# A change to a kernel

A Trainium2 kernel in raw Bass. Each change is traced through the code before it is run; then its result is given, and at the end why.

## The inputs

From the reference program:

~~~python
kernel_name = 'mk_flamingo_gated_d2_seqx_r8_46d71f'
~~~

The reference program's inputs, by name, type and shape:

~~~text
x: float32 [8, 100, 256]
ctx_512: float32 [8, 1444, 64]
g_xattn: float32 [2]
g_ffn: float32 [2]
L0_xattn_Wq: float32 [256, 256]
L0_xattn_Wkv_expand: float32 [512, 64]
L0_xattn_Wout: float32 [256, 256]
L0_ffn_router_w: float32 [8, 256]
L0_ffn_gate_up_proj: float32 [8, 256, 1024]
L0_ffn_down_proj: float32 [8, 512, 256]
L0_ffn_shared_gate_w: float32 [256, 512]
L0_ffn_shared_up_w: float32 [256, 512]
L0_ffn_shared_down_w: float32 [512, 256]
L1_xattn_Wq: float32 [2048, 256]
L1_xattn_w_kc_q: float32 [16, 128, 192]
L1_xattn_w_kc_kv: float32 [16, 128, 64]
L1_xattn_W_qr: float32 [16, 192, 64]
L1_xattn_W_kr: float32 [16, 64, 64]
L1_xattn_Wo: float32 [256, 2048]
L1_ffn_ln1_w: float32 [256]
L1_ffn_ln2_w: float32 [256]
L1_ffn_Wq: float32 [256, 4096]
L1_ffn_Wk: float32 [256, 512]
L1_ffn_Wv: float32 [256, 512]
L1_ffn_Wo: float32 [4096, 256]
L1_ffn_Wr: float32 [256, 32]
L1_ffn_expert_bias: float32 [32]
L1_ffn_Wg: float32 [32, 256, 128]
L1_ffn_Wu: float32 [32, 256, 128]
L1_ffn_Wd: float32 [32, 128, 256]
L1_ffn_Wsg: float32 [256, 128]
L1_ffn_Wsu: float32 [256, 128]
L1_ffn_Wsd: float32 [128, 256]
~~~

## The kernel

This version passes the check below. Parts that the changes do not touch are left out, as marked.

~~~python
import concourse.bass as bass
from concourse import mybir
from contextlib import ExitStack
fp32 = mybir.dt.float32
fp32r = mybir.dt.float32r
bf16 = mybir.dt.bfloat16
u32 = mybir.dt.uint32
ALU = mybir.AluOpType
ACT = mybir.ActivationFunctionType
AX = mybir.AxisListType
def flamingo(nc, a, out, scratch):
    P = 128
    B, S, D = a["x"].shape
    T = B * S
    NC = D // P
    HALF = T // 2
    HB = B // 2
    SK, DC = a["ctx_512"].shape[1:]
    EPS = 1e-5
    MASKED = -1e30
    HPC = 8
    HD0 = P // HPC
    E0 = a["L0_ffn_gate_up_proj"].shape[0]
    I0 = a["L0_ffn_down_proj"].shape[1]
    SL0 = I0 // P
    H1 = a["L1_xattn_w_kc_q"].shape[0]
    QB = a["L1_xattn_w_kc_q"].shape[2]
    QH = QB // 2
    KT = 12
# ... lines 30 to 35 stand in the diff
    HG = NH2 // G2
    E1 = a["L1_ffn_Wg"].shape[0]
    U0 = B * NC
    SCALE0 = float(HD0) ** -0.5
    SCALE1 = float(P) ** -0.5
    ctx = ExitStack()
    with ctx:
        def sb(name, shape, dt=fp32, stack=ctx):
            return stack.enter_context(nc.sbuf_tensor(name, shape, dt))
        def sem(name):
            return ctx.enter_context(nc.semaphore(name))
        xT = sb("xT", [P, NC, T])
        hT = sb("hT", [P, NC, T])
        xc = sb("xc", [P, NC, T])
        sq = sb("sq", [P, NC, T])
        rstd = sb("rstd", [P, T])
        ident = sb("ident", [P, P])
# ... lines 53 to 65 left out
        PS = ctx.enter_context(nc.psum_tensor("PS", [P, 8, 512], fp32))
        st = ExitStack()
# ... lines 68 to 78 left out
        k0T = sb("k0T", [P, NC, T], stack=st)
        v0 = sb("v0", [S, B, D], stack=st)
# ... lines 81 to 89 stand in the diff
                wf=sb(f"{tag}_wf", [P, 4, 6, P], stack=stack),
# ... lines 91 to 106 left out
        st = ExitStack()
# ... lines 108 to 115 left out
        moe0 = moe_memory("e0", st, True, False)
        st.close()
        st = ExitStack()
# ... lines 119 to 125 stand in the diff
        wqr = sb("wqr", [QH, HI, 2, DC], stack=st2)
        wkr = sb("wkr", [DC, HI, DC], stack=st2)
# ... lines 128 to 131 left out
        wqrT = sb("wqrT", [DC, HI, 2, QH], stack=st2)
        wkrT = sb("wkrT", [DC, HI, 2, DC], stack=st2)
# ... lines 134 to 161 stand in the diff
        h1 = sb("h1", [P, NC, T], stack=st)
        R = sb("R", [P, NC, T], stack=st)
        rope2 = sb("rope2", [P, 4, S], stack=st)
        st2 = ExitStack()
        swap = sb("swap", [P, P], stack=st2)
        kr = sb("kr", [P, G2, T], stack=st2)
# ... lines 168 to 171 left out
        st3 = ExitStack()
        wk2 = sb("wk2", [P, NC, G2 * P], stack=st3)
        wv2 = sb("wv2", [P, NC, G2 * P], stack=st3)
        k2 = sb("k2", [P, G2, T], stack=st3)
# ... lines 176 to 178 left out
        st3 = ExitStack()
        qc2 = sb("qc2", [P, B, HG, S], stack=st3)
# ... lines 181 to 189 stand in the diff
        sc2 = sb("sc2", [S, B, E1], stack=st)
        m82 = sb("m82", [S, B, 8], stack=st)
# ... lines 192 to 197 left out
        moe1 = moe_memory("e1", st, False, True)
        st.close()
        st = ExitStack()
        otok = sb("otok", [S, B, D], stack=st)
        st.close()
        stage = sem("stage")
# ... lines 204 to 209 left out
        p0 = {k: sem(f"l0_{k}") for k in ("q", "qe", "k", "v", "kx", "o", "vz")}
        ATT = ("s", "mx", "sub", "exp", "sum", "rec", "norm", "t", "pte", "pv", "pve")
        at = {k: sem(f"att_{k}") for k in ATT}
# ... lines 213 to 215 left out
        def moe_sems(tag):
            s = {k: sem(f"{tag}_{k}") for k in ("gu", "sg", "act", "ah", "al", "d", "whi", "wlo", "hm", "hh", "hl")}
            s["ld"] = [sem(f"{tag}_ld{i}") for i in range(4)]
            s["sc"] = [sem(f"{tag}_sc{i}") for i in range(2)]
            return s
        ms0, ms1 = moe_sems("m0"), moe_sems("m1")
        ms1["aw"] = sem("m1_aw")
# ... lines 223 to 230 stand in the diff
        block = ctx.enter_context(nc.Block())
        ENG = 5
        def end_stage(eng, turn):
            eng.drain().then_inc(stage, 1)
            eng.wait_ge(stage, turn * ENG)
        ST_TR, ST_N0, ST_PROJ0, ST_ATT0, ST_OUT0, ST_N1, ST_RT0, ST_MOE0, ST_RES0, ST_N2 = range(1, 11)
        NA = H1 // HI
        ST_XA = ST_N2 + 1
        ST_XB = ST_XA + NA
# ... lines 240 to 246 left out
        def toks(b):
            return slice(b * S, (b + 1) * S)
# ... lines 249 to 263 left out
        def _(sp):
# ... lines 265 to 330 left out
            with sp.Fori(0, NA) as it:
# ... lines 332 to 335 left out
                for n in range(2):
                    sp.dma_start(wqr[:, :, n, :], wqr_d[:, hs, n, :]).then_inc(xa["ld"], 16)
                sp.dma_start(wkr[:], wkr_d[:, hs, :]).then_inc(xa["ld"], 16)
                for n in range(2):
                    sp.dma_start(woh[:, :, n, :], wo1[:, hs, n, :]).then_inc(xa["ld"], 16)
# ... lines 341 to 361 stand in the diff
            sp.dma_start(wv2[:], a["L1_ffn_Wv"].rearrange("(c p) n -> p c n", p=P)).then_inc(fs["ldk"], 16)
            sp.dma_start(swap[:], a["swap_halves"]).then_inc(fs["ldk"], 16)
            for n in range(4):
                sp.dma_start(rope2[:, n, :], a["rope_f"][n]).then_inc(fs["tab"], 16)
# ... lines 366 to 399 left out
        def _(pool):
# ... lines 401 to 421 left out
            def normalise(m, n0, u):
# ... lines 423 to 430 stand in the diff
                    pool.wait_ge(at["pv"], u - 3)
                pool.tensor_tensor(kx[:, u % 4], k0T[:, c, None, toks(b)].to_broadcast([P, HPC, S]),
                                   hmask[:, :, None].to_broadcast([P, HPC, S]), ALU.mult).then_inc(p0["kx"], 1)
# ... lines 434 to 471 left out
            with pool.Fori(0, NA) as it:
                for u in range(2 * HI):
# ... lines 474 to 476 left out
                    pool.tensor_tensor(rr[:, u % 2, 0], rp[:, u % 2, 0], rp[:, u % 2, 1], ALU.subtract).then_inc(xa["rr"], 1)
                    pool.tensor_tensor(rr[:, u % 2, 1], rp[:, u % 2, 2], rp[:, u % 2, 3], ALU.add).then_inc(xa["rr"], 1)
                end_stage(pool, it + ST_XA)
# ... lines 480 to 500 stand in the diff
            with pool.Fori(0, G2) as it:
                pool.tensor_copy(vg[:], v2[:, :, bass.ds(it * P, P)]).then_inc(fs["vg"], 1)
# ... lines 503 to 517 left out
        def _(act):
# ... lines 519 to 525 left out
            def norm(t, src):
# ... lines 527 to 543 left out
            for b in range(0, B, 2):
                act.wait_ge(p0["v"], b // 2 + 1)
                act.activation(v0[:, b:b + 2, :], PS[0:S, b // 2, :].rearrange("p (b n) -> p b n", b=2),
                               ACT.Copy)
# ... lines 548 to 572 stand in the diff
            end_stage(act, ST_N1)
# ... lines 574 to 589 left out
            def high_act(m, ms, n, k, first, ready="aw"):
                act.wait_ge(ms[ready], n + 1)
                if not first:
                    act.wait_ge(ms["d"], n - 3)
                act.activation(m["ah"][:, k % 4], m["act"][:, k % 4], ACT.Copy).then_inc(ms["ah"], 1)
            def slices(m, ms, va, count, first, each, turn0, begin=0):
                for j in range(begin, count):
                    v = va + j
                    high_weights(m, ms, v, j % 4, turn0 + j // 4 + 1, first and j < 4, each)
                    for q in range(2):
# ... lines 600 to 606 stand in the diff
                    act.wait_ge(ms0["gu"], (ex - 1) * (2 * SL0))
                act.activation(moe0["hh"][:, slot], moe0["hs"][:], ACT.Copy).then_inc(ms0["hh"], 1)
# ... lines 609 to 615 left out
            moe0_turn(0, True)
# ... lines 617 to 622 stand in the diff
            end_stage(act, ST_N2)
            with act.Fori(0, NA) as it:
# ... lines 625 to 631 left out
                for s in range(2 * HI + 3):
# ... lines 633 to 638 left out
                    if u >= 0:
                        act.wait_ge(xa["qp"], it * (2 * HI) + u + 1)
                        dst = qs[:, (u % 2) * HB:(u % 2) * HB + HB, bass.ds(it * HI + u // 2, 1), :]
                        act.activation(dst[0:DC].rearrange("p b o s -> p (b o) s"),
                                       PS[0:DC, 6 + u % 2, 0:HALF].rearrange("p (b s) -> p b s", s=S), ACT.Copy).then_inc(xa["qhi"], 1)
                        if u >= 2:
                            act.wait_ge(xa["qst"], it * (2 * HI) + u - 1)
# ... lines 646 to 702 stand in the diff
            norm("r0", hT)
# ... lines 704 to 708 left out
            for n in range(2 * G2):
                act.wait_ge(fs["sw"], n + 1)
                act.activation(ksw[:, n // 2, half(n % 2)], PS[:, n, 0:HALF], ACT.Copy).then_inc(fs["swe"], 1)
            for b in range(B):
                act.wait_ge(fs["v"], b + 1)
# ... lines 714 to 732 stand in the diff
            act.wait_ge(ro2["lg"], 1)
            act.activation(sc2[:], PS[0:S, 0, 0:B * E1].rearrange("p (b e) -> p b e", e=E1), ACT.Sigmoid).then_inc(ro2["sig"], 1)
            act.activation(moe1["hh"][:, 0], h1[:], ACT.Copy).then_inc(ms1["hh"], 1)
# ... lines 736 to 740 left out
            with act.Fori(1, E1 // 4) as it:
                slices(moe1, ms1, it * 4, 4, False, 64, it)
# ... lines 743 to 748 stand in the diff
            end_stage(act, ST_FIN)
# ... lines 750 to 754 left out
        def _(dve):
# ... lines 756 to 760 left out
            def norm(t, src, dst, w=None):
# ... lines 762 to 786 left out
            def shift(m, n0, u):
                banks = PS[0:S, 2 * (u % 2):2 * (u % 2) + 2, 0:4 * S].rearrange("p k (h s) -> p k h s", h=4)
# ... lines 789 to 810 stand in the diff
                for c in range(NC):
# ... lines 812 to 849 left out
            def low_act(m, ms, n, k):
                dve.wait_ge(ms["ah"], n + 1)
                dve.tensor_tensor(m["al"][:, k % 4], m["act"][:, k % 4], m["ah"][:, k % 4].bitcast(fp32),
                                  ALU.subtract).then_inc(ms["al"], 1)
            def slices(m, ms, va, count, first, weighted, begin=0):
                for j in range(begin, count):
                    for q in range(2):
# ... lines 857 to 863 stand in the diff
                    dve.wait_ge(ms0["hl"], ex)
                dve.tensor_tensor(moe0["hs"][:], hT[:], moe0["sc"][:, slot:slot + 1, :].to_broadcast([P, NC, T]),
                                  ALU.mult).then_inc(ms0["hm"], 1)
# ... lines 867 to 878 left out
            with dve.Fori(1, E0 // 2 - 1) as it:
# ... lines 880 to 885 stand in the diff
            norm("n2", xT, hT)
            end_stage(dve, ST_N2)
            cosl, sinl, cosh, sinh = (ropeq[:, n, None, :].to_broadcast([QH, HB, S]) for n in range(4))
            with dve.Fori(0, NA) as it:
# ... lines 890 to 898 left out
                for u in range(2 * HI + 2):
                    if u < 2 * HI:
# ... lines 901 to 904 left out
                        lo = PS[0:QH, bl, 0:HALF].rearrange("p (b s) -> p b s", s=S)
                        hi = PS[0:QH, bl + 1, 0:HALF].rearrange("p (b s) -> p b s", s=S)
# ... lines 907 to 912 left out
                    if w >= 0:
                        dve.wait_ge(xa["qlo"], it * (2 * HI) + w + 1)
                        dst = qs[:, (w % 2) * HB:(w % 2) * HB + HB, bass.ds(it * HI + w // 2, 1), :]
                        dve.tensor_tensor(dst[DC:P].rearrange("p b o s -> p (b o) s"),
                                          PS[DC:P, 6 + w % 2, 0:HALF].rearrange("p (b s) -> p b s", s=S),
                                          qlo[DC:P, w % 2].bitcast(fp32).rearrange("p (b s) -> p b s", s=S),
# ... lines 919 to 966 stand in the diff
                    dve.scalar_tensor_tensor(dst, PS[:, c, 0:S], gates[:, 1:2], dst, ALU.mult, ALU.add)
                end_stage(dve, it + ST_XB)
# ... lines 969 to 1025 left out
            dve.tensor_tensor(moe1["hl"][:, 0], h1[:], moe1["hh"][:, 0].bitcast(fp32), ALU.subtract).then_inc(ms1["hl"], 1)
            end_stage(dve, ST_RT1)
            slices(moe1, ms1, 0, 4, True, True)
# ... lines 1029 to 1034 stand in the diff
                    n = 2 * c + h
                    dve.tensor_tensor(R[:, c, half(h)], R[:, c, half(h)], PS[:, 4 + n, 0:HALF], ALU.add).then_inc(fin, 1)
# ... lines 1037 to 1042 left out
        def _(pe):
            mm = pe.matmul
# ... lines 1045 to 1056 left out
            def norm(t, src):
# ... lines 1058 to 1086 left out
            def transpose_unit(m, n0, u):
                pe.wait_ge(at["norm"], n0 + u + 1)
                if u >= 1:
                    pe.wait_ge(at["pte"], n0 + u)
                for h in range(HPC):
                    last = pe.transpose(PS[0:S, 4 + h // 4, (h % 4) * S:(h % 4 + 1) * S], m["P"][:, u % 2, h, :], ident[0:S, 0:S])
                last.then_inc(at["t"], 1)
            def scores0(u):
# ... lines 1095 to 1098 left out
                for k in range(2):
                    bank = PS[0:S, 2 * (u % 2) + k, 0:4 * S]
# ... lines 1101 to 1104 left out
            def values0(u):
                pe.wait_ge(at["pte"], u + 1)
                if u >= 2:
                    pe.wait_ge(at["pve"], u - 1)
                for h in range(HPC):
# ... lines 1110 to 1122 stand in the diff
                    for i in range(NC):
                        last = mm(PS[:, c * 2 + h, 0:HALF], wo0T[:, i, c * P:(c + 1) * P], o0T[:, i, half(h)],
# ... lines 1125 to 1190 left out
            with pe.Fori(0, NA) as it:
# ... lines 1192 to 1214 left out
                for s in range(2 * HI + 2):
# ... lines 1216 to 1232 left out
                    if u >= 0:
# ... lines 1234 to 1237 left out
                        for c in range(2):
                            last = mm(PS[:, 6 + u % 2, 0:HALF], wp[:, u // 2, c, :], rr[:, u % 2, c], start=(c == 0), stop=(c == 1))
# ... lines 1240 to 1247 stand in the diff
                                            kr2[0:n, 4 * g + t].rearrange("p a d -> p (a d)"), ident[0:n, 0:n])
                    last.then_inc(xb["kt"], 1)
                pe.wait_ge(xb["pad"], it * 2 + 2)
# ... lines 1251 to 1297 stand in the diff
                        last = mm(PS[:, c, 0:S], w2x[:, h, c * P:(c + 1) * P], cx[:, h, :], start=(h == 0), stop=(h == H1 - 1))
                    last.then_inc(xb["pr"], 1)
# ... lines 1300 to 1319 left out
            with pe.Fori(0, G2) as it:
# ... lines 1321 to 1342 left out
                def values2(u):
                    pe.wait_ge(at["pte"], it * B + U0 + u + 1)
                    if u >= 1:
                        pe.wait_ge(at["pve"], it * B + U0 + u)
                    for k in range(2):
# ... lines 1348 to 1360 stand in the diff
                    for q in range(2):
                        for h in range(HG):
# ... lines 1363 to 1383 left out
def kernel(**inputs):
# ... lines 1385 to 1391 left out
    B, S, D = inputs["x"].shape
    SK, DC = inputs["ctx_512"].shape[1:]
# ... lines 1394 to 1414 left out
~~~

## The check

Each version is built for the chip and then run in the instruction-level simulator with its race detector on. The run must end, and the outputs must be finite and agree with the reference within bounds. A version can fail by a data race, a semaphore race, a deadlock, NaN or inf, wrong values, a read of memory that it has not written, or a refusal by the build. The simulator fills memory that was never written with NaN and refuses most reads of bytes that still belong to an earlier tile.

## Change 1, to the kernel above

~~~diff
--- before.py
+++ after.py
@@ -30,6 +30,7 @@
     KP = -(-SK // KT)
     KL = SK - (KT - 1) * KP
     SKP = SK + 2
+    HH = DC // 2
     KB = SKP // 3
     NH2 = a["L1_ffn_Wq"].shape[1] // P
     G2 = a["L1_ffn_Wk"].shape[1] // P
@@ -81,9 +82,9 @@
         kx = sb("kx", [P, 4, HPC, S], stack=st)
         vx = sb("vx", [S, 4, HPC * (P + HD0)], stack=st)
         o0T = sb("o0T", [P, NC, T], stack=st)
-        att0 = dict(D=sb("d0", [S, 2, HPC, S], stack=st), P=sb("p0", [S, 2, HPC, S], stack=st),
+        att0 = dict(D=sb("d0", [S, 3, HPC, S], stack=st), P=sb("p0", [S, 2, HPC, S], stack=st),
                     T=sb("pt0", [S, 2, HPC, S], stack=st), mx=sb("mx0", [S, 2, HPC], stack=st),
-                    sm=sb("sm0", [S, 2, HPC], stack=st))
+                    sm=sb("sm0", [S, 3, HPC], stack=st))
         st.close()
         def moe_memory(tag, stack, scaled, weighted):
             m = dict(
@@ -119,7 +120,6 @@
         HI = 4
         w2x = sb("w2x", [P, H1, D], stack=st)
         qs = sb("qs", [P, B, H1, S], fp32r, stack=st)
-        qlo = sb("qlo", [P, 2, HALF], fp32r, stack=st)
         st2 = ExitStack()
         wqh = sb("wqh", [P, HI, D], stack=st2)
         kcq = sb("kcq", [P, HI, QB], stack=st2)
@@ -134,28 +134,31 @@
         wp = sb("wp", [QH, HI, 2, P], stack=st2)
         ropeq = sb("ropeq", [QH, 4, S], stack=st2)
         qhk = sb("qhk", [P, 2, HALF], stack=st2)
+        qlo = sb("qlo", [P, 2, HALF], fp32r, stack=st2)
         rp = sb("rp", [QH, 2, 4, HALF], stack=st2)
         rr = sb("rr", [QH, 2, 2, HALF], stack=st2)
         st2.close()
         st3 = ExitStack()
-        kin = sb("kin", [KP, KT, DC], stack=st3)
-        kcos = sb("kcos", [KP, KT, DC], stack=st3)
-        ksin = sb("ksin", [KP, KT, DC], stack=st3)
-        kt1 = sb("kt1", [KP, KT, DC], stack=st3)
-        kt2 = sb("kt2", [KP, KT, DC], stack=st3)
-        kr2 = sb("kr2", [KP, KT, 2, DC], stack=st3)
+        def key_view(flat, n):
+            return flat[0:KP, n * KT * DC:(n + 1) * KT * DC].rearrange("p (t d) -> p t d", d=DC)
+        kin = key_view(rstd[:], 0)
+        kcos, ksin = (key_view(hT[:].rearrange("p c t -> p (c t)"), n) for n in range(2))
+        cx = xc[:].rearrange("p c t -> p (c t)").rearrange("p (h s) -> p h s", s=S)
+        kr2 = xc[:].rearrange("p c t -> p (c t)")[0:KP, 0:KT * 2 * DC].rearrange("p (t n d) -> p t n d", n=2, d=DC)
         kv2 = sb("kv2", [KP, KT, 2, DC], fp32r, stack=st3)
         kth = sb("kth", [P, SKP], fp32r, stack=st3)
         ktl = sb("ktl", [P, SKP], fp32r, stack=st3)
         qb = sb("qb", [P, H1, S], fp32r, stack=st3)
-        pr = sb("pr", [S, 2, SK], stack=st3)
-        nmx = sb("nmx", [S, 2], stack=st3)
-        sums = sb("sums", [S, 2, 2], stack=st3)
-        rsum = sb("rsum", [S, 2, 2], stack=st3)
-        pf = sb("pf", [KP, 2, 4, S], stack=st3)
-        pth = sb("pth", [KP, KT, 4, S], fp32r, stack=st3)
-        ptl = sb("ptl", [KP, KT, 4, S], fp32r, stack=st3)
-        cx = sb("cx", [P, H1, S], stack=st3)
+        pr_all = sb("pr", [P, 2, SK], stack=st3)
+        pr = [sq[:].rearrange("p c t -> p (c t)")[0:S, 0:SK]] + [pr_all[0:S, n] for n in range(2)]
+        kt1, kt2 = (key_view(pr_all[:].rearrange("p n k -> p (n k)"), n) for n in range(2))
+        mx3 = sb("mx3", [S, 3, 3], stack=st3)
+        nmx = sb("nmx", [S, 3], stack=st3)
+        sums = sb("sums", [S, 3, 3], stack=st3)
+        tsum = sb("tsum", [S, 3], stack=st3)
+        rsum = sb("rsum", [S, 3], stack=st3)
+        pth = sb("pth", [KP, 2, KT, 4, S], fp32r, stack=st3)
+        ptl = sb("ptl", [KP, 2, KT, 4, S], fp32r, stack=st3)
         st3.close()
         st.close()
         st = ExitStack()
@@ -181,9 +184,9 @@
         qs2 = sb("qs2", [P, B, HG, S], stack=st3)
         vg = sb("vg", [S, B, P], stack=st3)
         o2 = sb("o2", [P, HG, B, S], stack=st3)
-        att2 = dict(D=sb("d2", [S, 2, HG, S], stack=st3), P=sb("p2", [S, 2, HG, S], stack=st3),
+        att2 = dict(D=sb("d2", [S, 3, HG, S], stack=st3), P=sb("p2", [S, 2, HG, S], stack=st3),
                     T=sb("pt2", [S, 2, HG, S], stack=st3), mx=sb("mx2", [S, 2, HG], stack=st3),
-                    sm=sb("sm2", [S, 2, HG], stack=st3))
+                    sm=sb("sm2", [S, 3, HG], stack=st3))
         st3.close()
         st2.close()
         lg2 = sb("lg2", [S, B, E1], stack=st)
@@ -223,8 +226,8 @@
         ms0["aw"] = ms0["act"]
         xa = {k: sem(f"xa_{k}") for k in ("ld", "rope", "t", "te", "td", "f", "fe", "fd", "qh", "qhe", "qb", "rp", "rr", "qp",
                                           "qlo", "qhi", "qst")}
-        xb = {k: sem(f"xb_{k}") for k in ("ld", "tab", "z", "k1", "k2", "kr", "kvh", "kvl", "kt", "kth", "ktl", "pad",
-                                          "qb", "s", "mx", "ex", "sum", "rec", "nrm", "t", "pf", "ph", "pl", "pv", "cx", "pr")}
+        xb = {k: sem(f"xb_{k}") for k in ("ld", "tab", "z", "k1", "kr", "kvh", "kvl", "kt", "kth", "ktl", "pad",
+                                          "qb", "s", "m3", "mx", "ex", "sum", "rec", "nrm", "t", "ph", "pl", "pv", "cx", "pr")}
         fs = {k: sem(f"f_{k}") for k in ("ldk", "tab", "k", "sw", "swe", "v", "m",
                                          "ldq", "ldo", "vg", "q", "qc", "o")}
         fin, fo_t, fo_e, stored = sem("fin"), sem("fo_t"), sem("fo_e"), sem("stored")
@@ -341,21 +344,24 @@
                     sp.dma_start(kckv[:, :, n, :], kv_d[:, hs, :]).then_inc(xa["ld"], 16)
                 sp.drain().then_inc(stage, 1)
             sp.wait_ge(stage, (ST_XA + NA - 1) * ENG)
-            def key_tiles(t, d):
-                sp.dma_start(d[:, 0:KT - 1, :], t[0:KP * (KT - 1), :].rearrange("(t p) d -> p t d", p=KP))
             sp.wait_ge(xb["z"], 3)
             for tab, src in ((kcos, a["rope_kcos"]), (ksin, a["rope_ksin"])):
                 sp.dma_start(tab[:, 0:KT - 1, :], src[0:KP * (KT - 1), :].rearrange("(t p) d -> p t d", p=KP)).then_inc(xb["tab"], 16)
                 sp.dma_start(tab[0:KL, KT - 1, :], src[KP * (KT - 1):SK, :]).then_inc(xb["tab"], 16)
-            with sp.Fori(0, B) as it:
-                sp.wait_ge(stage, (it + ST_XB - 1) * ENG)
-                cb = a["ctx_512"][bass.ds(it, 1), :, :]
+            def load_keys(b):
+                cb = a["ctx_512"][bass.ds(b, 1), :, :]
                 sp.dma_start(kin[:, 0:KT - 1, :],
                              cb[:, 0:KP * (KT - 1), :].rearrange("o (t p) d -> p (o t) d", p=KP)).then_inc(xb["ld"], 16)
                 sp.dma_start(kin[0:KL, KT - 1, :],
                              cb[:, KP * (KT - 1):SK, :].rearrange("o p d -> p (o d)")).then_inc(xb["ld"], 16)
+            load_keys(0)
+            with sp.Fori(0, B - 1) as it:
+                sp.wait_ge(stage, (it + ST_XB - 1) * ENG)
+                sp.wait_ge(xb["kr"], it * 3 + 3)
+                load_keys(it + 1)
                 sp.drain().then_inc(stage, 1)
-            sp.wait_ge(stage, (ST_XB + B - 1) * ENG)
+            sp.wait_ge(stage, (ST_XB + B - 2) * ENG)
+            end_stage(sp, ST_XB + B - 1)
             for t in range(ST_N3, ST_KV):
                 end_stage(sp, t)
             sp.dma_start(wk2[:], a["L1_ffn_Wk"].rearrange("(c p) n -> p c n", p=P)).then_inc(fs["ldk"], 16)
@@ -423,8 +429,8 @@
                 pool.wait_ge(at["rec"], n0 + u + 1)
                 if u >= 2:
                     pool.wait_ge(at["t"], n0 + u - 1)
-                pool.tensor_tensor(m["P"][:, u % 2], m["D"][:, u % 2],
-                                   m["sm"][:, u % 2, :, None].to_broadcast([S, HPC, S]), ALU.mult).then_inc(at["norm"], 1)
+                pool.tensor_tensor(m["P"][:, u % 2], m["D"][:, u % 3],
+                                   m["sm"][:, u % 3, :, None].to_broadcast([S, HPC, S]), ALU.mult).then_inc(at["norm"], 1)
             def expand(u):
                 b, c = u // NC, u % NC
                 if u >= 4:
@@ -480,21 +486,14 @@
             pool.memset(kin[:], 0.0).then_inc(xb["z"], 1)
             pool.memset(kcos[:], 0.0).then_inc(xb["z"], 1)
             pool.memset(ksin[:], 0.0).then_inc(xb["z"], 1)
-            HH = DC // 2
             with pool.Fori(0, B) as it:
                 pool.tensor_copy(qb[:], qs[:, bass.ds(it, 1), :, :].rearrange("p o h s -> p (o h) s")).then_inc(xb["qb"], 1)
-                pool.wait_ge(xb["tab"], 64)
-                pool.wait_ge(xb["ld"], it * 32 + 32)
-                pool.tensor_tensor(kt1[:], kin[:], kcos[:], ALU.mult).then_inc(xb["k1"], 1)
-                pool.tensor_tensor(kt2[:, :, 0:HH], kin[:, :, HH:DC], ksin[:, :, 0:HH], ALU.mult).then_inc(xb["k2"], 1)
-                pool.tensor_tensor(kt2[:, :, HH:DC], kin[:, :, 0:HH], ksin[:, :, HH:DC], ALU.mult).then_inc(xb["k2"], 1)
-                pool.wait_ge(xb["k1"], it + 1)
-                pool.wait_ge(xb["k2"], it * 2 + 2)
-                for n in range(2):
-                    pool.tensor_tensor(kr2[:, :, n, :], kt1[:], kt2[:], ALU.add).then_inc(xb["kr"], 1)
+                pool.wait_ge(xb["kvh"], it + 1)
+                pool.tensor_tensor(kv2[:, :, 1, :], kr2[:, :, 0, :], kv2[:, :, 0, :].bitcast(fp32), ALU.subtract).then_inc(xb["kvl"], 1)
                 for h in range(H1):
                     pool.wait_ge(xb["rec"], it * H1 + h + 1)
-                    pool.tensor_tensor(pr[:, h % 2, :], pr[:, h % 2, :], rsum[:, h % 2, 1:2].to_broadcast([S, SK]), ALU.mult).then_inc(xb["nrm"], 1)
+                    pool.tensor_tensor(pr[h % 3], pr[h % 3], rsum[:, h % 3:h % 3 + 1].to_broadcast([S, SK]),
+                                       ALU.mult).then_inc(xb["nrm"], 1)
                 end_stage(pool, it + ST_XB)
             for t in range(ST_N3, ST_F):
                 end_stage(pool, t)
@@ -548,25 +547,23 @@
             end_stage(act, ST_PROJ0)
             def exps(m, n0, u, scale):
                 act.wait_ge(at["sub"], n0 + u + 1)
-                act.activation(m["D"][:, u % 2], m["D"][:, u % 2], ACT.Exp, scale=scale).then_inc(at["exp"], 1)
+                act.activation(m["D"][:, u % 3], m["D"][:, u % 3], ACT.Exp, scale=scale).then_inc(at["exp"], 1)
             def keep_transposed(m, n0, u):
                 act.wait_ge(at["t"], n0 + u + 1)
                 if u >= 2:
                     act.wait_ge(at["pv"], n0 + u - 1)
                 act.activation(m["T"][:, u % 2].rearrange("p (k h) s -> p k (h s)", k=2), PS[0:S, 4:6, 0:4 * S],
                                ACT.Copy).then_inc(at["pte"], 1)
-            for s in range(U0):
-                exps(att0, 0, s, SCALE0)
-                if s >= 1:
-                    keep_transposed(att0, 0, s - 1)
-                if s >= 2:
-                    u = s - 2
-                    act.wait_ge(at["pv"], u + 1)
-                    act.activation(o0T[:, u % NC, toks(u // NC)], PS[:, 6 + u % 2, 0:S], ACT.Copy).then_inc(at["pve"], 1)
-            keep_transposed(att0, 0, U0 - 1)
-            for u in (U0 - 2, U0 - 1):
+            def keep0(u):
                 act.wait_ge(at["pv"], u + 1)
                 act.activation(o0T[:, u % NC, toks(u // NC)], PS[:, 6 + u % 2, 0:S], ACT.Copy).then_inc(at["pve"], 1)
+            for s in range(U0 + 3):
+                if s < U0:
+                    exps(att0, 0, s, SCALE0)
+                if 2 <= s < U0 + 2:
+                    keep_transposed(att0, 0, s - 2)
+                if s >= 3:
+                    keep0(s - 3)
             end_stage(act, ST_ATT0)
             end_stage(act, ST_OUT0)
             norm("n1", None)
@@ -600,7 +597,8 @@
                         k = 2 * j + q
                         n = 2 * va + k
                         gate(m, ms, n, k, first and k < 2)
-                        high_act(m, ms, n, k, first and k < 4)
+                        if not (first and k == 0):
+                            high_act(m, ms, n - 1, (k - 1) % 8, first and k < 5)
             def scaled_high(ex, slot, first):
                 act.wait_ge(ms0["hm"], ex + 1)
                 if not first:
@@ -617,6 +615,7 @@
             with act.Fori(1, E0 // 2) as it:
                 moe0_turn(it, False)
             slices(moe0, ms0, E0 * SL0, SL0, False, 48, E0)
+            high_act(moe0, ms0, 2 * (E0 + 1) * SL0 - 1, 2 * SL0 - 1, False)
             end_stage(act, ST_MOE0)
             end_stage(act, ST_RES0)
             norm("n2", None)
@@ -646,57 +645,43 @@
                         act.activation(qlo[DC:P, u % 2], PS[DC:P, 6 + u % 2, 0:HALF], ACT.Copy).then_inc(xa["qlo"], 1)
                 end_stage(act, it + ST_XA)
             with act.Fori(0, B) as it:
-                act.wait_ge(xb["kr"], it * 2 + 2)
-                act.activation(kv2[:, :, 0, :], kr2[:, :, 0, :], ACT.Copy).then_inc(xb["kvh"], 1)
                 for g in range(3):
                     act.wait_ge(xb["kt"], it * 3 + g + 1)
                     n = 4 * KP if g < 2 else 3 * KP + KL
                     act.activation(kth[:, g * 4 * KP:g * 4 * KP + n], PS[:, g, 0:n], ACT.Copy).then_inc(xb["kth"], 1)
-                def exp_head(h):
-                    act.wait_ge(xb["mx"], it * H1 + h + 1)
-                    if h >= 2:
-                        act.wait_ge(xb["t"], it * (3 * H1) + 3 * (h - 2) + 3)
-                    bs = 3 * (h % 2)
-                    act.activation(pr[:, h % 2, 0:2 * KB].rearrange("p (g n) -> p g n", g=2), PS[0:S, bs:bs + 2, 0:KB],
-                                   ACT.Exp, bias=nmx[:, h % 2:h % 2 + 1], accum_out=sums[:, h % 2, 0:1]).then_inc(xb["ex"], 1)
-                    act.activation(pr[:, h % 2, 2 * KB:SK], PS[0:S, bs + 2, 0:KB - 2],
-                                   ACT.Exp, bias=nmx[:, h % 2:h % 2 + 1], accum_out=sums[:, h % 2, 1:2]).then_inc(xb["ex"], 1)
-                def keep_group(h, g):
+                act.activation(kv2[:, :, 0, :], kr2[:, :, 0, :], ACT.Copy).then_inc(xb["kvh"], 1)
+                def exp_part(h, g):
                     k = 3 * h + g
-                    n = k % 2
-                    act.wait_ge(xb["t"], it * (3 * H1) + k + 1)
-                    if k >= 2:
-                        act.wait_ge(xb["pl"], it * (3 * H1) + k - 1)
-                        act.wait_ge(xb["ph"], it * (3 * H1) + k - 1)
-                    if g < 2:
-                        act.activation(pf[:, n].rearrange("p t s -> p (t s)"), PS[0:KP, 6, 0:4 * S], ACT.Copy).then_inc(xb["pf"], 1)
-                    else:
-                        act.activation(pf[:, n, 0:3].rearrange("p t s -> p (t s)"), PS[0:KP, 6, 0:3 * S], ACT.Copy)
-                        act.activation(pf[0:KL, n, 3], PS[0:KL, 6, 3 * S:4 * S], ACT.Copy).then_inc(xb["pf"], 1)
+                    if g == 0:
+                        act.wait_ge(xb["mx"], it * H1 + h + 1)
+                        if h >= 3:
+                            act.wait_ge(xb["t"], it * (3 * H1) + 3 * (h - 3) + 3)
+                    n = KB if g < 2 else SK - 2 * KB
+                    act.activation(pr[h % 3][:, g * KB:g * KB + n], PS[0:S, k % 5, 0:n], ACT.Exp, bias=nmx[:, h % 3:h % 3 + 1],
+                                   accum_out=sums[:, h % 3, g:g + 1]).then_inc(xb["ex"], 1)
                 def high_group(h, g):
                     k = 3 * h + g
-                    n = k % 2
-                    act.wait_ge(xb["pf"], it * (3 * H1) + k + 1)
-                    if h % 4 == 0 and h >= 4 and g == 0:
-                        act.wait_ge(xb["pv"], it * (H1 // 4) + h // 4)
+                    bank = PS[:, 5 + k % 2, 0:4 * S]
+                    act.wait_ge(xb["t"], it * (3 * H1) + k + 1)
+                    if h % 4 == 0 and h >= 8 and g == 0:
+                        act.wait_ge(xb["pv"], it * (H1 // 4) + h // 4 - 1)
+                    p = pth[:, (h // 4) % 2, 4 * g:4 * g + 4, h % 4, :]
                     if g < 2:
-                        act.activation(pth[:, 4 * g:4 * g + 4, h % 4, :], pf[:, n], ACT.Copy).then_inc(xb["ph"], 1)
+                        act.activation(p, bank[0:KP].rearrange("p (t s) -> p t s", s=S), ACT.Copy).then_inc(xb["ph"], 1)
                     else:
-                        act.activation(pth[:, 8:11, h % 4, :], pf[:, n, 0:3], ACT.Copy)
-                        act.activation(pth[0:KL, 11, h % 4, :], pf[0:KL, n, 3], ACT.Copy).then_inc(xb["ph"], 1)
-                def keep_context(q):
-                    act.wait_ge(xb["pv"], it * (H1 // 4) + q + 1)
-                    act.activation(cx[:, 4 * q:4 * q + 4, :].rearrange("p h s -> p (h s)"), PS[:, 7, 0:4 * S],
-                                   ACT.Copy).then_inc(xb["cx"], 1)
-                exp_head(0)
-                for h in range(H1):
-                    if h + 1 < H1:
-                        exp_head(h + 1)
+                        act.activation(p[:, 0:3], bank[0:KP, 0:3 * S].rearrange("p (t s) -> p t s", s=S), ACT.Copy)
+                        act.activation(p[0:KL, 3], bank[0:KL, 3 * S:4 * S], ACT.Copy).then_inc(xb["ph"], 1)
+                for h in range(-2, H1 + 5):
+                    if h >= 8 and h % 4 == 0:
+                        q = h // 4 - 2
+                        act.wait_ge(xb["pv"], it * (H1 // 4) + q + 1)
+                        act.activation(cx[:, 4 * q:4 * q + 4, :].rearrange("p h s -> p (h s)"), PS[:, 7, 0:4 * S],
+                                       ACT.Copy).then_inc(xb["cx"], 1)
                     for g in range(3):
-                        keep_group(h, g)
-                        high_group(h, g)
-                    if h % 4 == 3:
-                        keep_context(h // 4)
+                        if 0 <= h < H1:
+                            high_group(h, g)
+                        if h + 2 < H1:
+                            exp_part(h + 2, g)
                 end_stage(act, it + ST_XB)
             norm("n3", None)
             end_stage(act, ST_N3)
@@ -714,19 +699,16 @@
                 act.activation(v2[:, b, :], PS[0:S, b, :], ACT.Copy)
             end_stage(act, ST_KR)
             with act.Fori(0, G2) as it:
-                for s in range(B):
-                    exps(att2, it * B + U0, s, SCALE1)
-                    if s >= 1:
-                        keep_transposed(att2, it * B + U0, s - 1)
-                    if s >= 2:
-                        act.wait_ge(at["pv"], it * B + U0 + s - 1)
-                        act.activation(o2[:, :, s - 2, :].rearrange("p (k h) s -> p k h s", k=2),
+                for s in range(B + 3):
+                    if s < B:
+                        exps(att2, it * B + U0, s, SCALE1)
+                    if 2 <= s < B + 2:
+                        keep_transposed(att2, it * B + U0, s - 2)
+                    if s >= 3:
+                        u = s - 3
+                        act.wait_ge(at["pv"], it * B + U0 + u + 1)
+                        act.activation(o2[:, :, u, :].rearrange("p (k h) s -> p k h s", k=2),
                                        PS[:, 6:8, 0:4 * S].rearrange("p k (h s) -> p k h s", h=4), ACT.Copy).then_inc(at["pve"], 1)
-                keep_transposed(att2, it * B + U0, B - 1)
-                for u in (B - 2, B - 1):
-                    act.wait_ge(at["pv"], it * B + U0 + u + 1)
-                    act.activation(o2[:, :, u, :].rearrange("p (k h) s -> p k h s", k=2),
-                                   PS[:, 6:8, 0:4 * S].rearrange("p k (h s) -> p k h s", h=4), ACT.Copy).then_inc(at["pve"], 1)
                 end_stage(act, it + ST_F)
             norm("r1", R)
             end_stage(act, ST_R1)
@@ -743,6 +725,8 @@
             act.wait_ge(ms1["ld"][0], (E1 // 4) * 64 + 48)
             high_weights(moe1, ms1, E1, 0, E1 // 4, False, 64)
             for k in range(2):
+                if k == 0:
+                    high_act(moe1, ms1, 2 * E1 - 1, 7, False)
                 gate(moe1, ms1, 2 * E1 + k, k, False)
                 high_act(moe1, ms1, 2 * E1 + k, k, False, "act")
             end_stage(act, ST_MOE1)
@@ -789,22 +773,22 @@
                 dve.wait_ge(at["s"], n0 + u + 1)
                 dve.tensor_reduce(m["mx"][:, u % 2].rearrange("p (k h) -> p k h", k=2), banks, AX.X, ALU.max).then_inc(at["mx"], 1)
                 dve.wait_ge(at["mx"], n0 + u + 1)
-                if u >= 2:
-                    dve.wait_ge(at["norm"], n0 + u - 1)
-                dve.tensor_tensor(m["D"][:, u % 2].rearrange("p (k h) s -> p k h s", k=2), banks,
+                if u >= 3:
+                    dve.wait_ge(at["norm"], n0 + u - 2)
+                dve.tensor_tensor(m["D"][:, u % 3].rearrange("p (k h) s -> p k h s", k=2), banks,
                                   m["mx"][:, u % 2].rearrange("p (k h) -> p k h", k=2)[:, :, :, None].to_broadcast([S, 2, 4, S]),
                                   ALU.subtract).then_inc(at["sub"], 1)
             def inverse_sum(m, n0, u):
                 dve.wait_ge(at["exp"], n0 + u + 1)
-                dve.tensor_reduce(m["mx"][:, u % 2], m["D"][:, u % 2], AX.X, ALU.add).then_inc(at["sum"], 1)
+                dve.tensor_reduce(m["mx"][:, u % 2], m["D"][:, u % 3], AX.X, ALU.add).then_inc(at["sum"], 1)
                 dve.wait_ge(at["sum"], n0 + u + 1)
-                dve.reciprocal(m["sm"][:, u % 2], m["mx"][:, u % 2]).then_inc(at["rec"], 1)
+                dve.reciprocal(m["sm"][:, u % 3], m["mx"][:, u % 2]).then_inc(at["rec"], 1)
             def softmax_units(m, n0, count):
                 for s in range(count + 1):
+                    if s >= 1:
+                        inverse_sum(m, n0, s - 1)
                     if s < count:
                         shift(m, n0, s)
-                    if s >= 1:
-                        inverse_sum(m, n0, s - 1)
             softmax_units(att0, 0, B * NC)
             end_stage(dve, ST_ATT0)
             def residual(done, base, gcol):
@@ -857,7 +841,8 @@
                         k = 2 * j + q
                         n = 2 * va + k
                         product(m, ms, n, k, first and k < 4, j % 4 if weighted else None, q)
-                        low_act(m, ms, n, k)
+                        if not (first and k == 0):
+                            low_act(m, ms, n - 1, (k - 1) % 8)
             def scale_tokens(ex, slot, first, turn):
                 dve.wait_ge(ms0["sc"][slot], turn * 16)
                 if not first:
@@ -880,6 +865,7 @@
                 moe0_turn(it, False)
             moe0_turn(E0 // 2 - 1, False, last=True)
             slices(moe0, ms0, E0 * SL0, SL0, False, False)
+            low_act(moe0, ms0, 2 * (E0 + 1) * SL0 - 1, 2 * SL0 - 1)
             end_stage(dve, ST_MOE0)
             residual(None, 4, 2)
             end_stage(dve, ST_RES0)
@@ -919,48 +905,64 @@
                                           ALU.subtract).then_inc(xa["qst"], 1)
                 end_stage(dve, it + ST_XA)
             with dve.Fori(0, B) as it:
-                dve.wait_ge(xb["kvh"], it + 1)
-                dve.tensor_tensor(kv2[:, :, 1, :], kr2[:, :, 0, :], kv2[:, :, 0, :].bitcast(fp32), ALU.subtract).then_inc(xb["kvl"], 1)
+                dve.wait_ge(xb["ld"], it * 32 + 32)
+                dve.wait_ge(xb["tab"], 64)
+                dve.tensor_tensor(kt1[:], kin[:], kcos[:], ALU.mult).then_inc(xb["k1"], 1)
+                dve.tensor_tensor(kt2[:, :, 0:HH], kin[:, :, HH:DC], ksin[:, :, 0:HH], ALU.mult).then_inc(xb["k1"], 1)
+                dve.tensor_tensor(kt2[:, :, HH:DC], kin[:, :, 0:HH], ksin[:, :, HH:DC], ALU.mult).then_inc(xb["k1"], 1)
+                dve.wait_ge(xb["k1"], it * 3 + 3)
+                for g in range(3):
+                    tl = slice(4 * g, 4 * g + 4)
+                    dve.tensor_tensor(kr2[:, tl], kt1[:, tl, None, :].to_broadcast([KP, 4, 2, DC]),
+                                      kt2[:, tl, None, :].to_broadcast([KP, 4, 2, DC]), ALU.add).then_inc(xb["kr"], 1)
                 for g in range(3):
                     dve.wait_ge(xb["kth"], it * 3 + g + 1)
                     n = 4 * KP if g < 2 else 3 * KP + KL
                     cols = slice(g * 4 * KP, g * 4 * KP + n)
                     dve.tensor_tensor(ktl[:, cols], PS[:, g, 0:n], kth[:, cols].bitcast(fp32), ALU.subtract).then_inc(xb["ktl"], 1)
-                dve.wait_ge(xb["ktl"], it * 3 + 1)
-                dve.tensor_copy(kth[:, SK:SKP], kth[:, 0:2]).then_inc(xb["pad"], 1)
-                dve.tensor_copy(ktl[:, SK:SKP], ktl[:, 0:2]).then_inc(xb["pad"], 1)
+                    if g == 0:
+                        dve.wait_ge(xb["ktl"], it * 3 + 1)
+                        dve.tensor_copy(kth[:, SK:SKP], kth[:, 0:2]).then_inc(xb["pad"], 1)
+                        dve.tensor_copy(ktl[:, SK:SKP], ktl[:, 0:2]).then_inc(xb["pad"], 1)
+                def inverse(h):
+                    dve.wait_ge(xb["ex"], it * (3 * H1) + 3 * h + 3)
+                    if h >= 3:
+                        dve.wait_ge(xb["nrm"], it * H1 + h - 2)
+                    dve.tensor_reduce(tsum[:, h % 3:h % 3 + 1], sums[:, h % 3], AX.X, ALU.add).then_inc(xb["sum"], 1)
+                    dve.wait_ge(xb["sum"], it * H1 + h + 1)
+                    dve.reciprocal(rsum[:, h % 3:h % 3 + 1], tsum[:, h % 3:h % 3 + 1]).then_inc(xb["rec"], 1)
+                def maximum_part(h, g):
+                    k = 3 * h + g
+                    dve.wait_ge(xb["s"], it * (3 * H1) + k + 1)
+                    dve.tensor_reduce(mx3[:, h % 3, g:g + 1], PS[0:S, k % 5, 0:KB], AX.X, ALU.max).then_inc(xb["m3"], 1)
                 def maximum(h):
-                    bs = 3 * (h % 2)
-                    dve.wait_ge(xb["s"], it * H1 + h + 1)
-                    if h >= 2:
-                        dve.wait_ge(xb["ex"], it * (2 * H1) + 2 * h - 2)
-                    dve.tensor_reduce(nmx[:, h % 2:h % 2 + 1], PS[0:S, bs:bs + 3, 0:KB], AX.XY, ALU.max, negate=True).then_inc(xb["mx"], 1)
-                def inverse(h):
-                    dve.wait_ge(xb["ex"], it * (2 * H1) + 2 * h + 2)
-                    if h >= 2:
-                        dve.wait_ge(xb["nrm"], it * H1 + h - 1)
-                    dve.tensor_tensor(rsum[:, h % 2, 0:1], sums[:, h % 2, 0:1], sums[:, h % 2, 1:2], ALU.add).then_inc(xb["sum"], 1)
-                    dve.wait_ge(xb["sum"], it * H1 + h + 1)
-                    dve.reciprocal(rsum[:, h % 2, 1:2], rsum[:, h % 2, 0:1]).then_inc(xb["rec"], 1)
+                    dve.wait_ge(xb["m3"], it * (3 * H1) + 3 * h + 3)
+                    if h >= 3:
+                        dve.wait_ge(xb["ex"], it * (3 * H1) + 3 * (h - 3) + 3)
+                    dve.tensor_reduce(nmx[:, h % 3:h % 3 + 1], mx3[:, h % 3], AX.X, ALU.max, negate=True).then_inc(xb["mx"], 1)
                 def low_group(h, g):
                     k = 3 * h + g
-                    n = k % 2
+                    bank = PS[:, 5 + k % 2, 0:4 * S]
+                    lo, hi = (t[:, (h // 4) % 2, 4 * g:4 * g + 4, h % 4, :] for t in (ptl, pth))
                     dve.wait_ge(xb["ph"], it * (3 * H1) + k + 1)
                     if g < 2:
-                        dve.tensor_tensor(ptl[:, 4 * g:4 * g + 4, h % 4, :], pf[:, n], pth[:, 4 * g:4 * g + 4, h % 4, :].bitcast(fp32),
+                        dve.tensor_tensor(lo, bank[0:KP].rearrange("p (t s) -> p t s", s=S), hi.bitcast(fp32),
                                           ALU.subtract).then_inc(xb["pl"], 1)
                     else:
-                        dve.tensor_tensor(ptl[:, 8:11, h % 4, :], pf[:, n, 0:3], pth[:, 8:11, h % 4, :].bitcast(fp32), ALU.subtract)
-                        dve.tensor_tensor(ptl[0:KL, 11, h % 4, :], pf[0:KL, n, 3], pth[0:KL, 11, h % 4, :].bitcast(fp32),
+                        dve.tensor_tensor(lo[:, 0:3], bank[0:KP, 0:3 * S].rearrange("p (t s) -> p t s", s=S),
+                                          hi[:, 0:3].bitcast(fp32), ALU.subtract)
+                        dve.tensor_tensor(lo[0:KL, 3], bank[0:KL, 3 * S:4 * S], hi[0:KL, 3].bitcast(fp32),
                                           ALU.subtract).then_inc(xb["pl"], 1)
-                maximum(0)
-                inverse(0)
-                for h in range(H1):
-                    if h + 1 < H1:
-                        maximum(h + 1)
+                for h in range(-3, H1):
+                    if 0 <= h + 1 < H1:
                         inverse(h + 1)
                     for g in range(3):
-                        low_group(h, g)
+                        if h + 3 < H1:
+                            maximum_part(h + 3, g)
+                        if h >= 0:
+                            low_group(h, g)
+                    if h + 3 < H1:
+                        maximum(h + 3)
                 for c in range(NC):
                     dve.wait_ge(xb["pr"], it * NC + c + 1)
                     dst = xT[:, c, bass.ds(it * S, S)]
@@ -1029,6 +1031,7 @@
             with dve.Fori(1, E1 // 4) as it:
                 slices(moe1, ms1, it * 4, 4, False, True)
             slices(moe1, ms1, E1, 1, False, False)
+            low_act(moe1, ms1, 2 * E1 + 1, 1)
             end_stage(dve, ST_MOE1)
             for c in range(NC):
                 for h in range(2):
@@ -1110,13 +1113,13 @@
                     last = mm(PS[:, 6 + u % 2, 0:S], vx[:, u % 4, h * P:(h + 1) * P], att0["T"][:, u % 2, h, :],
                               start=(h == 0), stop=(h == HPC - 1))
                 last.then_inc(at["pv"], 1)
-            for s in range(U0 + 2):
+            for s in range(U0 + 3):
                 if s < U0:
                     scores0(s)
-                if s >= 2:
-                    values0(s - 2)
-                if 1 <= s <= U0:
-                    transpose_unit(att0, 0, s - 1)
+                if s >= 3:
+                    values0(s - 3)
+                if 2 <= s < U0 + 2:
+                    transpose_unit(att0, 0, s - 2)
             end_stage(pe, ST_ATT0)
             for c in range(NC):
                 for h in range(2):
@@ -1240,8 +1243,8 @@
                         last.then_inc(xa["qp"], 1)
                 end_stage(pe, it + ST_XA)
             with pe.Fori(0, B) as it:
-                pe.wait_ge(xb["kr"], it * 2 + 2)
                 for g in range(3):
+                    pe.wait_ge(xb["kr"], it * 3 + g + 1)
                     for t in range(4):
                         n = KP if 4 * g + t < KT - 1 else KL
                         last = pe.transpose(PS[:, g, t * KP:t * KP + n],
@@ -1251,47 +1254,46 @@
                 pe.wait_ge(xb["ktl"], it * 3 + 3)
                 pe.wait_ge(xb["qb"], it + 1)
                 def score_part(h, g):
-                    if h >= 2 and g == 0:
-                        pe.wait_ge(xb["ex"], it * (2 * H1) + 2 * h - 2)
-                    bank = PS[0:S, 3 * (h % 2) + g, 0:KB]
+                    k = 3 * h + g
+                    if k >= 5:
+                        pe.wait_ge(xb["ex"], it * (3 * H1) + k - 4)
+                    bank = PS[0:S, k % 5, 0:KB]
                     mm(bank, qb[:, h, :], kth[:, g * KB:(g + 1) * KB], start=True, stop=False)
-                    last = mm(bank, qb[:, h, :], ktl[:, g * KB:(g + 1) * KB], start=False, stop=True)
-                    if g == 2:
-                        last.then_inc(xb["s"], 1)
+                    mm(bank, qb[:, h, :], ktl[:, g * KB:(g + 1) * KB], start=False, stop=True).then_inc(xb["s"], 1)
                 def turn_part(h, g):
                     k = 3 * h + g
                     if g == 0:
                         pe.wait_ge(xb["nrm"], it * H1 + h + 1)
-                    if k >= 1:
-                        pe.wait_ge(xb["pf"], it * (3 * H1) + k)
+                    if k >= 2:
+                        pe.wait_ge(xb["pl"], it * (3 * H1) + k - 1)
                     for t in range(4):
                         tile_ = 4 * g + t
                         n = KP if tile_ < KT - 1 else KL
-                        last = pe.transpose(PS[0:n, 6, t * S:(t + 1) * S], pr[:, h % 2, tile_ * KP:tile_ * KP + n], ident[0:S, 0:S])
+                        last = pe.transpose(PS[0:n, 5 + k % 2, t * S:(t + 1) * S], pr[h % 3][:, tile_ * KP:tile_ * KP + n],
+                                            ident[0:S, 0:S])
                     last.then_inc(xb["t"], 1)
-                def values(q):
-                    pe.wait_ge(xb["pl"], it * (3 * H1) + 12 * (q + 1))
-                    pe.wait_ge(xb["kvl"], it + 1)
-                    if q >= 1:
-                        pe.wait_ge(xb["cx"], it * (H1 // 4) + q)
-                    for t in range(KT):
+                def values(q, part):
+                    if part == 0:
+                        pe.wait_ge(xb["pl"], it * (3 * H1) + 12 * (q + 1))
+                        pe.wait_ge(xb["kvl"], it + 1)
+                        if q >= 1:
+                            pe.wait_ge(xb["cx"], it * (H1 // 4) + q)
+                    for t in range(3 * part, 3 * part + 3):
                         n = KP if t < KT - 1 else KL
                         for m, p_ in enumerate((pth, ptl)):
                             last = mm(PS[:, 7, 0:4 * S], kv2[0:n, t].rearrange("p a d -> p (a d)"),
-                                      p_[0:n, t].rearrange("p h s -> p (h s)"),
+                                      p_[0:n, q % 2, t].rearrange("p h s -> p (h s)"),
                                       start=(t == 0 and m == 0), stop=(t == KT - 1 and m == 1))
-                    last.then_inc(xb["pv"], 1)
-                for g in range(3):
-                    score_part(0, g)
-                for g in range(3):
-                    score_part(1, g)
-                for h in range(H1):
+                    if part == 3:
+                        last.then_inc(xb["pv"], 1)
+                for h in range(-3, H1 + 4):
                     for g in range(3):
-                        turn_part(h, g)
-                        if h + 2 < H1:
-                            score_part(h + 2, g)
-                    if h % 4 == 3:
-                        values(h // 4)
+                        if 0 <= h < H1:
+                            turn_part(h, g)
+                        if h + 3 < H1:
+                            score_part(h + 3, g)
+                    if h >= 4:
+                        values(h // 4 - 1, h % 4)
                 pe.wait_ge(xb["cx"], it * (H1 // 4) + H1 // 4)
                 for c in range(NC):
                     for h in range(H1):
@@ -1348,13 +1350,13 @@
                         last = mm(PS[:, 6 + k, 0:4 * S], vg[:, u, :], att2["T"][:, u % 2, 4 * k:4 * k + 4, :].rearrange("p h s -> p (h s)"),
                                   start=True, stop=True)
                     last.then_inc(at["pv"], 1)
-                for s in range(B + 2):
+                for s in range(B + 3):
                     if s < B:
                         scores2(s)
-                    if s >= 2:
-                        values2(s - 2)
-                    if 1 <= s <= B:
-                        transpose_unit(att2, it * B + U0, s - 1)
+                    if s >= 3:
+                        values2(s - 3)
+                    if 2 <= s < B + 2:
+                        transpose_unit(att2, it * B + U0, s - 2)
                 pe.wait_ge(at["pve"], it * B + U0 + B)
                 pe.wait_ge(fs["ldo"], it * 16 + 16)
                 for c in range(NC):
~~~

### Trace

1. Hunks in order.
- `HH` becomes a shared constant.
- `att0` gets three slots in `D` and `sm`.
- `qlo` moves into `st2`.
- In `st3`, `kin` lies on `rstd`, `kcos`/`ksin` on `hT`, `cx` and `kr2` both on `xc`, `pr[0]` on `sq`, and `kt1`/`kt2` on `pr_all`. `pf` goes; `pth`/`ptl` double.
- `att2` gets the same extra slots.
- Semaphores `k2` and `pf` go, `m3` comes.
- SP prefetches keys, and its loop runs B-1 trips.
- Pool normalises from `u % 3`. The rotary products move to DVE, `kvl` to Pool.
- ACT attention lags one unit more. `high_act` is deferred by one; tail calls are added.
- ACT, DVE and PE in the cross attention use score banks `k % 5`, transpose banks `5 + k % 2`, context bank 7.
- DVE puts `inverse_sum` before `shift`, and `low_act` is deferred.
- PE `values0`/`values2` lag three, transposes two.

2. Do the views fit? `PS[0:S, b//2, :]` split as two D gives D = 256 and NC = 2. `PS[0:S, b, :]` bounds B by 8, and `qs` halves indicate DC = 64. A key view needs 12*64 = 768 columns. `rstd` has B*S columns, so with B = 8, S must be at least 96. Then `hT` and `xc` hold 1536, exactly two key views and exactly `kr2`. This is consistent, but not proved here. `pr_all` flat has 2*SK columns.

3. Space. With S = 96, H1 = 16 and SK near 1024, new `st3` has `pth`+`ptl` 73728, `kv2` 6144, `kth`+`ktl` about 8208, `qb` 6144, `pr` 8192: about 102.4 kB. The old `st3` was about 96.3 kB plus `qlo` 3072 outside. Growth is about 3 kB. Lines 53 to 65 are left out, so the total cannot be formed; growth is small.

4. Key loading. Pool memsets `kin`, `kcos`, `ksin` after the last XA stage; SP waits `xb["z"], 3` before any load. DVE waits `ld` for 32 at it = 0. SP issues the next load only after `kr` reaches 3, which follows DVE's reads of `kin`. At it = 1 DVE waits 64. Loads of two turns never mix below a threshold, so full multiples of 32 mean landed data.

5. SP stage counts. Trips 0 to B-2 each increment once after waiting for the previous stage. Then comes `wait_ge(stage, (ST_XB + B - 2) * ENG)` and `end_stage(sp, ST_XB + B - 1)`. That is B increments in all, none early.

6. Can `cx` overwrite `kr2` while it is read? Readers are PE transposes, ACT's `kvh` copy and Pool's `kvl` subtract. `values(q, 0)` waits `kvl, it + 1`, and ACT writes `cx` only after `pv`. In the next turn DVE writes `kr2` after the stage, and it had waited `pr`, so PE is done with `cx`.

7. `kt1`/`kt2` against `pr[1]`, `pr[2]`. ACT's exps wait `mx`, which DVE increments after its `kr` adds in its FIFO. The adds have all inputs at partition 0, and outputs have three free dims.

8. Key transposes. PE waits `kr` it*3+g+1 and writes banks 0 to 2. ACT and DVE drain them through `kth` and `ktl`. The pad copies wait `ktl` it*3+1 and read columns 0:2, already written by both. PE's scores wait `pad` 2 and `ktl` 3.

9. Score banks. Part k writes `k % 5` and waits `ex` ≥ k-4, so exp part k-5 is complete. That exp waited `mx`, hence `m3`, so DVE's read is over as well. k = 5 waits 1: ACT's `exp_part(0,0)` needs `mx` 1, from scores 0 to 2 alone. No cycle at the start.

10. Middle trip, h = 1. PE: turn k = 3 waits `nrm` 2 and `pl` 2; score 12 waits `ex` 8; score 14 waits `ex` 10, which is `exp_part(3,0)`. ACT step 1 does `high_group(1,0)`, then `exp_part(3,0)`, needing `mx` 4 from DVE step 0 and `t` 3. DVE step 1 begins with `inverse(2)`, waiting `ex` 9 from ACT step 0. Each wait points to an earlier item; the pattern repeats with h.

11. Slots of three. `nmx` reuse waits `ex` of h-3; `rsum` waits `nrm` h-2; `pr` waits `t` of h-3. `sums` slot h%3 is rewritten after `mx` of h, and DVE had already done `inverse(h-3)`. `mx3` is written and read by DVE, with `m3` waited before the read.

12. Transposed probabilities. Banks 5 and 6: turn k waits `pl` k-1, so part k-2 is read by ACT and DVE. DVE reads only after `ph`, so the two never share the bank at once. The `pth` slot changes at h = 8 with `pv` ≥ 1; DVE's `ptl` write follows that `ph`.

13. Values. q = 0 runs at h = 4 to 7. ACT at h = 8 waits `pv` 1 and keeps bank 7 before `values(1,0)`, which waits `cx` 1. The last: PE ends at h = H1+3 with part 3 of q = H1/4-1; ACT's range ends at H1+4, taking that q. The open group in bank 7 shares it with no other matmul.

14. Attention lag. `shift(u)` waits `norm` ≥ u-2, so D slot u-3 is free. `inverse_sum(u+3)` comes after `shift(u+3)`, which waited for `norm` of u, so `sm` is safe. PE `values0(u)` at step u+3 waits `pve` u-1, from ACT step u+1. `keep_transposed(u)` at ACT step u+2 waits `pv` of u-2, from PE step u+1. Pool's `expand(u+4)` waits for values u, which needs kx up to u+3 only. In `values2(u)`, `pve` of u-1 comes from ACT step u+2. All ranges reach the last unit.

15. Does deferral in the expert stages block? ACT does gate n, then high n-1 on slot (k-1)%4; k = 0 gives slot 3, correct when each turn has eight units. DVE does product n, then low n-1. The tails cover the final unit: moe0 in both engines; moe1 with `high_act(2*E1-1, 7)` before gate 2*E1, and `low_act(2*E1+1, 1)` at the end. DVE's low 2*E1-1 finds `ah` 2*E1. A gate n still follows high n-2, so a two-slot gate buffer stays covered.

16. One open place: PE's expert order is left out. Were it to need `ah`/`al` of n before issuing gate-up n+1, or drain at each turn, ACT would stick. The moved gates and the unchanged PE imply a lag there, though it is unseen.

17. Weighing: no fault was found in the printed lines. The riskiest new access is `cx` over `kr2` in `xc`, closed by `pe.wait_ge(xb["kvl"], it + 1)` ahead of `pv`. The residual risks are the unseen PE expert order and unseen space. The forecast is a pass; a deadlock in the expert stages would be next.

Verdict before the run: it passes the check (chance of passing: 79 in 100).

### Result

The version passed the check.

## Why change 1 passed

A near version failed with a data race:

~~~text
RaceCondition: Single-core race (core 0)
WRITE(sm2) without proper synchronization with prior op READ(sm2) which is Pool instruction #324, but this WRITE is only synchronized with Pool instructions through #323.
Prior Instruction I-1063 :  PL TensorTensor wait:S[att_rec]>=R[Pool_tmp_1060] out=[dt.float32@p2_set:[[1600, 100], [1, 800]]] in=[dt.float32@d2_set:[[2400, 100], [1, 800]], dt.float32@sm2_set:[[16, 100], [1, 8], [0, 100]]] op=AluOpType.mult  update:S[att_norm]++1
Current Instruction I-4229 : DVE Reciprocal wait:S[att_sum]>=R[DVE_tmp_4220] out=[dt.float32@sm2_set:[[16, 100], [1, 8]]] in=[dt.float32@mx2_set:[[16, 100], [1, 8]]]  update:S[att_rec]++1
~~~

From that version to this one:

~~~diff
--- before.py
+++ after.py
@@ -85,5 +85,5 @@
         att0 = dict(D=sb("d0", [S, 3, HPC, S], stack=st), P=sb("p0", [S, 2, HPC, S], stack=st),
                     T=sb("pt0", [S, 2, HPC, S], stack=st), mx=sb("mx0", [S, 2, HPC], stack=st),
-                    sm=sb("sm0", [S, 2, HPC], stack=st))
+                    sm=sb("sm0", [S, 3, HPC], stack=st))
         st.close()
         def moe_memory(tag, stack, scaled, weighted):
@@ -187,5 +187,5 @@
         att2 = dict(D=sb("d2", [S, 3, HG, S], stack=st3), P=sb("p2", [S, 2, HG, S], stack=st3),
                     T=sb("pt2", [S, 2, HG, S], stack=st3), mx=sb("mx2", [S, 2, HG], stack=st3),
-                    sm=sb("sm2", [S, 2, HG], stack=st3))
+                    sm=sb("sm2", [S, 3, HG], stack=st3))
         st3.close()
         st2.close()
@@ -431,5 +431,5 @@
                     pool.wait_ge(at["t"], n0 + u - 1)
                 pool.tensor_tensor(m["P"][:, u % 2], m["D"][:, u % 3],
-                                   m["sm"][:, u % 2, :, None].to_broadcast([S, HPC, S]), ALU.mult).then_inc(at["norm"], 1)
+                                   m["sm"][:, u % 3, :, None].to_broadcast([S, HPC, S]), ALU.mult).then_inc(at["norm"], 1)
             def expand(u):
                 b, c = u // NC, u % NC
@@ -783,5 +783,5 @@
                 dve.tensor_reduce(m["mx"][:, u % 2], m["D"][:, u % 3], AX.X, ALU.add).then_inc(at["sum"], 1)
                 dve.wait_ge(at["sum"], n0 + u + 1)
-                dve.reciprocal(m["sm"][:, u % 2], m["mx"][:, u % 2]).then_inc(at["rec"], 1)
+                dve.reciprocal(m["sm"][:, u % 3], m["mx"][:, u % 2]).then_inc(at["rec"], 1)
             def softmax_units(m, n0, count):
                 for s in range(count + 1):
~~~

The easiest place to break is the attention softmax. DVE now runs `inverse_sum(m, n0, s - 1)` before `shift(m, n0, s)`. When unit u's reciprocal is written, the last norm wait DVE has passed is the one in `shift(u)`: `dve.wait_ge(at["norm"], n0 + u - 2)`. It proves Pool's normalise done only through unit u-3. In the passing kernel `shift(u+1)` came first and waited for `n0 + u`, covering unit u-1, so two `sm` slots were enough.

The near version had the new order but kept `sm[:, u % 2]`. Reciprocal u overwrote the slot that Pool's normalise of unit u-2 may still be reading. The message names that pair: DVE Reciprocal writes `sm2`, Pool TensorTensor #324 reads it, and DVE is synchronised only through #323, one short. With `u % 3` the slot's previous reader is unit u-3, exactly what the wait covers. The rule comes from the message and the code: a rewrite must be ordered after the slot's last reader on another engine. Why `sm0` was not the tensor reported is not shown; Pool's left-out order of expand and normalise likely ordered it.

In cross attention the `cx` over `kr2` alias is held by PE's `kvl` wait before `pv`.

On a chip. No chip run of this version is shown, and a pass in the simulator leaves that open.

The trace in hindsight. The forecast was right. Step 14 decided it: `shift(u+3)` waits for `n0 + u + 1`, so unit u is normalised before `sm` slot u % 3 is rewritten.
Step 2, "exactly two key views": the message gives S = 100, so with B = 8 `hT` and `xc` hold 1600 columns against 1536.
Step 3, "With S = 96" and "Growth is about 3 kB": at S = 100, under its own H1 and SK, new `st3` is 105744 bytes against 98448, less 3200 for `qlo`, so about 4.1 kB.
Step 12, "slot changes at h = 8": it changes first at h = 4; h = 8 is the first reuse.
Steps 2 and 3 guessed shapes; step 16 rested on left-out lines. The pass settles the space and PE expert-order doubts.

To carry over. When a software pipeline's stages are reordered on one engine, recount for every rotating buffer which reader the last passed wait covers, since one buffer's wait (here `D`) may have silently protected another (`sm`).
